# A change to a kernel

A Trainium2 kernel in raw Bass. Each change is traced through the code before it is run; then its result is given, and at the end why.

## The inputs

From the reference program:

~~~python
kernel_name = 'mk_prb_d1_jaxref_r4_5bc7a8'
_drawn_inputs = setup_inputs
def setup_inputs(seed: int=0):
    np.random.seed(seed)
    _w = jnp.asarray
    def _L0_attn_setup():
        import jax, jax.numpy as jnp
        import numpy as np
        D_MODEL = 256
        N_HEADS = 16
        D_HEAD = D_MODEL // N_HEADS
        WIN = 64
        NEG_INF = -1e+30
        def _band_mask(nb: int):
            ti = jnp.arange(WIN)[:, None]
            tj = jnp.arange(2 * WIN)[None, :]
            base = (tj >= ti + 1) & (tj <= ti + WIN)
            first = base & (tj >= WIN)
            rest = jnp.broadcast_to(base, (nb - 1, WIN, 2 * WIN))
            return jnp.concatenate([first[None], rest], axis=0)
        key = jax.random.key(seed)
        k1, k2, k3 = jax.random.split(key, 3)
        B, L = (4, 1024)
        x = jax.random.normal(k1, (B, L, D_MODEL), dtype=jnp.float32)
        w_qkv = jax.random.normal(k2, (D_MODEL, 3 * D_MODEL), dtype=jnp.float32) * (1.0 / np.sqrt(D_MODEL))
        w_out = jax.random.normal(k3, (D_MODEL, D_MODEL), dtype=jnp.float32) * (1.0 / np.sqrt(D_MODEL))
        return {'x': x, 'w_qkv': w_qkv, 'w_out': w_out}
    _L0_attn_in = _L0_attn_setup()
    def _L0_ffn_setup():
        import jax, jax.numpy as jnp
        import numpy as np
        E = 8
        K = 2
        CAP_FACTOR = 1.0
        key = jax.random.key(seed)
        k0, k1, k2, k3 = jax.random.split(key, 4)
        B, S, M, H = (4, 512, 256, 1024)
        x = jax.random.normal(k0, (B, S, M), jnp.float32)
        wg = jax.random.normal(k1, (M, E), jnp.float32) * 0.02
        w1 = jax.random.normal(k2, (E, M, H), jnp.float32) * 0.02
        b1 = jnp.zeros((E, H), jnp.float32)
        w2 = jax.random.normal(k3, (E, H, M), jnp.float32) * 0.02
        b2 = jnp.zeros((E, M), jnp.float32)
        return {'x': x, 'wg': wg, 'w1': w1, 'b1': b1, 'w2': w2, 'b2': b2}
    _L0_ffn_in = _L0_ffn_setup()
    _d = {'L0_attn_x': _L0_attn_in['x'], 'L0_attn_w_qkv': _L0_attn_in['w_qkv'], 'L0_attn_w_out': _L0_attn_in['w_out'], 'L0_ffn_wg': _L0_ffn_in['wg'], 'L0_ffn_w1': _L0_ffn_in['w1'], 'L0_ffn_b1': _L0_ffn_in['b1'], 'L0_ffn_w2': _L0_ffn_in['w2'], 'L0_ffn_b2': _L0_ffn_in['b2']}
    _x0 = _d['L0_attn_x']
    _d['L0_attn_x'] = jax.random.normal(jax.random.fold_in(jax.random.key(seed), 1), (4, 1024, 256), dtype=_x0.dtype)
    del _x0
    return _d
def setup_inputs(seed=0):
    import zlib
    import numpy as np
    out = dict(_drawn_inputs(seed))
    spreads = {'L0_ffn_b1': (0.0, 0.1), 'L0_ffn_b2': (0.0, 0.1)}
    factors = {}
    for name, (base, spread) in spreads.items():
        noise = np.random.default_rng([zlib.crc32(name.encode()), seed]).standard_normal(out[name].shape)
        drawn = base * np.exp(spread * noise) if base else spread * noise
        out[name] = jnp.asarray(drawn.astype(out[name].dtype))
    for name, factor in factors.items():
        out[name] = (out[name] * factor).astype(out[name].dtype)
    return out
~~~

## The kernel

This version passes the check below. Parts that the changes do not touch are left out, as marked.

~~~python
import concourse.bass as bass
from concourse import mybir
from contextlib import ExitStack
fp32 = mybir.dt.float32
fp32r = mybir.dt.float32r
bf16 = mybir.dt.bfloat16
u32 = mybir.dt.uint32
i32 = mybir.dt.int32
ALU = mybir.AluOpType
ACT = mybir.ActivationFunctionType
AX = mybir.AxisListType
P = 128
B, L, D = 4, 1024, 256
N = B * L
KD = D // P
NT = N // P
E, K, H = 8, 2, 1024
CAP = K * N // E
HC = H // P
ST = CAP // P
HALF = CAP // 2
NH, DH, WIN = 16, 16, 64
# ... lines 23 to 28 left out
def alone(eng, sem, value):
    eng.wait_ge(sem, value)
    eng.sem_inc(Mem.passed, 1)
def split_products(pe, out, pairs, n_start=True, n_stop=True):
    last, n = None, 3 * len(pairs)
# ... lines 34 to 39 left out
def norm_phase(nc, m, x, xn_dram, wg, b1, w_qkv, w_out, w1):
    G, C = 4, 4
    TURNS = NT // (G * C)
    ctx = ExitStack()
    with ctx:
        sb = lambda n, s, d: ctx.enter_context(nc.sbuf_tensor(n, s, d))
        sem = lambda n: ctx.enter_context(nc.semaphore(n))
        ps = lambda n: ctx.enter_context(nc.psum_tensor(n, [P, 512], fp32))
        each = lambda n: [sem(f"{n}{c}") for c in range(C)]
        xin = [sb(f"n_xin{c}", [P, TURNS * G, D], fp32) for c in range(C)]
        xnb = [sb(f"n_xn{c}", [P, TURNS * G, D], fp32) for c in range(C)]
        stats = sb("n_stats", [P, TURNS * C, G, 6], fp32)
        total, gap, spread, gap2, mean, var, std, rstd, shift = (
            sb(f"n_{n}", [P, TURNS * C, G], fp32)
            for n in ("total", "gap", "spread", "gap2", "mean", "var", "std", "rstd", "shift"))
        warm = sb("n_warm", [P, 512], bf16)
# ... lines 56 to 62 stand in the diff
        wgs = sb("n_wg", [P, KD, E], fp32)
        raw_b1 = sb("n_rawb1", [E * HC, P], fp32)
        psT = [ps(f"n_psT{i}") for i in range(4)]
        psL, psX, psB = ps("n_psL"), ps("n_psX"), ps("n_psB")
        x_in = [sem(f"n_x_in{i}") for i in range(TURNS * C)]
        norm_done, xn_out = each("n_norm_done"), sem("n_xn_out")
        wg_in, w_in, weights_in, warm_set = sem("n_wg_in"), sem("n_w_in"), sem("n_weights_in"), sem("n_warm_set")
# ... lines 70 to 75 stand in the diff
        xv = x.rearrange("b (t p) d -> p (b t) d", p=P)
        xnv = xn_dram.rearrange("(t p) d -> p t d", p=P)
        block = ctx.enter_context(nc.Block())
        TD = KD * C
        def normalise(eng, n, tiles):
            i, c = n // C, n % C
            for j in tiles:
                eng.tensor_scalar(xnb[c][:, i * G + j, :], xin[c][:, i * G + j, :], mean[:, n, j:j + 1], rstd[:, n, j:j + 1],
                                  ALU.subtract, ALU.mult).then_inc(norm_done[c], 1)
        @block.sync
        def _(sp):
            for i in range(TURNS):
                for c in range(C):
                    t = (i * C + c) * G
                    sp.dma_start(xin[c][:, i * G:(i + 1) * G, :], xv[:, t:t + G, :]).then_inc(x_in[i * C + c], 16)
            sp.dma_start(m.raw_qkv[:, :, :], w_qkv.rearrange("(k p) n -> p k n", p=P)).then_inc(weights_in, 16)
            sp.dma_start(m.raw_out[:, :, :], w_out.rearrange("(k p) n -> p k n", p=P)).then_inc(weights_in, 16)
            sp.dma_start(m.raw1[:, :, :], w1[0].rearrange("(k p) h -> p k h", p=P)).then_inc(weights_in, 16)
# ... lines 94 to 98 left out
            sp.wait_ge(weights_in, 48)
            sp.wait_ge(xn_out, 16 * TURNS * C)
        @block.gpsimd
        def _(pool):
            pool.memset(m.eye[:, :], 0.0).then_inc(made, 1)
# ... lines 104 to 113 stand in the diff
                pool.wait_ge(made, n)
                for first in range(2):
                    for s in range(2):
                        part = m.mask[s * WIN:(s + 1) * WIN, first, :]
                        pool.affine_select(out=part, in_=part, compare_op=ALU.is_ge, fill=NEG,
                                           base=-1 if sign == 1 else WIN, pattern=[[sign, 2 * WIN]],
                                           channel_multiplier=-sign).then_inc(made, 1)
# ... lines 121 to 126 stand in the diff
                ins.then_inc(chain, 1)
                dve.wait_ge(chain, value)
            def statistics(n):
                dve.wait_ge(x_in[n], 16)
                for j in range(G):
                    ins = dve.bn_stats(stats[:, n, j, :], xin[n % C][:, n // C * G + j, :])
                return ins
            def variances(q, ins):
                pair = slice(2 * q, 2 * q + 2)
# ... lines 136 to 145 left out
            def finish(q):
                pair = slice(2 * q, 2 * q + 2)
                dve.wait_ge(std_done, q + 1)
                dve.reciprocal(rstd[:, pair, :], std[:, pair, :]).then_inc(recip_done, 1)
                dve.wait_ge(recip_done, q + 1)
# ... lines 151 to 157 stand in the diff
            for q in range(PAIRS):
                statistics(2 * q)
                if q:
                    finish(q - 1)
                variances(q, statistics(2 * q + 1))
            finish(PAIRS - 1)
            dve.wait_ge(consts, 3)
# ... lines 165 to 170 stand in the diff
        def _(act):
            act.dma_start(wgs[:, :, :], wg.rearrange("(k p) e -> p k e", p=P)).then_inc(wg_in, 16)
            act.dma_start(raw_b1[:, :], b1.rearrange("e (c p) -> (e c) p", p=P)).then_inc(w_in, 16)
            act.sem_inc(xT_done, 4)
            act.sem_inc(lT_copied, 1)
            act.sem_inc(l_copied, 1)
            act.wait_ge(consts, 3)
            act.activation(warm_out[:, :], eps[:, :], ACT.Sqrt)
            def roots(q):
                pair = slice(2 * q, 2 * q + 2)
                act.wait_ge(var_done, q + 1)
                act.activation(std[:, pair, :], var[:, pair, :], ACT.Sqrt, bias=eps[:, 0:1]).then_inc(std_done, 1)
            def scaled(q):
                act.wait_ge(rstd_done, q + 1)
# ... lines 185 to 191 stand in the diff
                act.wait_ge(lT_done, i + 2)
                act.activation(lT[:, :], psL[:, :], ACT.Copy).then_inc(lT_copied, 1)
            def logits_in(i):
                act.wait_ge(l_done, i + 1)
                act.activation(m.logits[:, i * C * G:(i + 1) * C * G, :].rearrange("p (c j) e -> p j c e", c=C),
                               psX[:, :].rearrange("p (j c r) -> p j c r", j=G, c=C)[:, :, :, 0:E],
                               ACT.Copy).then_inc(l_copied, 1)
            roots(0)
            for n in range(TURNS * C):
# ... lines 201 to 210 stand in the diff
                if c == 1 and i:
                    logits_in(i - 1)
            logits_out(TURNS - 1)
            logits_in(TURNS - 1)
        @block.tensor
        def _(pe):
# ... lines 217 to 221 left out
            pe.wait_ge(consts, 3)
            pe.wait_ge(wg_in, 16)
            for i in range(TURNS):
                for c in range(C):
                    pe.wait_ge(norm_done[c], G * (i + 1))
                    pe.wait_ge(xT_done, i * TD + KD * (c + 1))
# ... lines 228 to 232 left out
                pe.wait_ge(xT_done, 4 + (i + 1) * TD)
# ... lines 234 to 245 left out
            pe.transpose(psB[:, 0:E * HC], raw_b1[:, :], m.eye[0:E * HC, 0:E * HC]).then_inc(b1_t, 1)
def route_phase(nc, m, xn_dram, w2, b2):
    C = K * NT
    ctx = ExitStack()
    with ctx:
        sb = lambda n, s, d: ctx.enter_context(nc.sbuf_tensor(n, s, d))
        sem = lambda n: ctx.enter_context(nc.semaphore(n))
# ... lines 253 to 288 stand in the diff
        sh_done = sem("r_sh_done")
        ex_done = sem("r_ex_done")
        oh_done = sem("r_oh_done")
# ... lines 292 to 307 stand in the diff
            sp.wait_ge(late_in, 16 * (1 + E))
            sp.wait_ge(item_free, 2 * 2 + UT)
            sp.dma_start(m.vs0[0:WIN, 1:UT, :], m.va0[WIN:P, 0:UT - 1, :]).then_inc(m.shift_in, 16)
# ... lines 311 to 353 stand in the diff
                                             psA[n % 2][:, :].rearrange("p (n t) -> p n t", t=WIN),
                                             ACT.Copy, scale=m.parity[:, s:s + 1])
                else:
                    ins = act.activation(m.k0[:, n // 2, WIN:WIN + UL], psA[n % 2][:, :], ACT.Copy)
                ins.then_inc(item_free, 1)
            for g in range(C // R):
# ... lines 360 to 383 stand in the diff
                w = slice(n % 2 * D + n // 2 * P, n % 2 * D + (n // 2 + 1) * P)
                split_products(pe, psA[n % 2][:, :],
                               [(m.wqkv_h[:, k, w], m.wqkv_l[:, k, w], xTh[:, k, :], xTl[:, k, :])
                                for k in range(KD)]).then_inc(item_done, 1)
            pe.matmul(tab_ps[:, 0:2 * E * ST], zeros[:, :], zeros[:, :], start=True, stop=False)
            for g in range(C // R):
                pe.wait_ge(item_free, 4 + g - 1)
                tile, vc = slice(g * P, (g + 1) * P), slice(2 * D, 3 * D)
                split_products(pe, psA[g % 2][:, 0:D],
                               [(xTh[:, k, tile], xTl[:, k, tile], m.wqkv_h[:, k, vc], m.wqkv_l[:, k, vc])
                                for k in range(KD)]).then_inc(item_done, 1)
# ... lines 395 to 400 left out
            pe.matmul(tab_ps[:, 0:2 * E * ST], zeros[:, :], zeros[:, :], start=False, stop=True).then_inc(tab_done, 1)
        @block.vector
        def _(dve):
            count = [0]
            def link(ins):
                count[0] += 1
                ins.then_inc(chain, 1)
# ... lines 408 to 470 stand in the diff
                                          ALU.mult, ALU.add))
def moe_phase(nc, m, xn_dram, w1, w2, y_dram):
    YR, FR = len(m.y_out), 4
    ctx = ExitStack()
    with ctx:
        sb = lambda n, s, d: ctx.enter_context(nc.sbuf_tensor(n, s, d))
        sem = lambda n: ctx.enter_context(nc.semaphore(n))
        ps = lambda n: ctx.enter_context(nc.psum_tensor(n, [P, 512], fp32))
        raw1, raw2, w1h, w1l = m.raw1, m.raw2, m.w1h, m.w1l
# ... lines 480 to 489 left out
        raw1_in, raw2_in, xnr_in = sem("m_raw1_in"), sem("m_raw2_in"), sem("m_xnr_in")
# ... lines 491 to 513 left out
        def _(sp):
# ... lines 515 to 533 left out
        def _(pool):
# ... lines 535 to 560 left out
        def _(act):
# ... lines 562 to 564 left out
            def x_high(e, groups):
# ... lines 566 to 588 left out
        def _(dve):
# ... lines 590 to 593 left out
            def x_low(e, groups):
# ... lines 595 to 626 left out
        def _(pe):
# ... lines 628 to 640 left out
            def body(e, last):
# ... lines 642 to 656 left out
                for s in range(ST):
# ... lines 658 to 660 left out
                    pe.wait_ge(yb_done, e * ST + s + 1)
# ... lines 662 to 667 left out
def attention_phase(nc, m, x, xn_dram, y_dram, out):
    UT = L // 2 // P
    UL = UT * P
    UB = UL // WIN
# ... lines 672 to 678 stand in the diff
        [("o", t) for t in range(UT)] + [("v", t) for t in range(UT)]
    NI = len(ITEMS)
    O_FIRST = 2 + 2 * KD
    PRO = NI - UT
    PARTS = {"x": UT, "q": 3 * KD, "k": 3 * KD, "o": 3 * KD, "v": 3 * KD}
# ... lines 684 to 687 left out
    for i, (kind, _) in enumerate(ITEMS):
# ... lines 689 to 694 left out
    PR, PTR, YG = 8, 8, 4
    GRP = 4
    ctx = ExitStack()
    with ctx:
        sb = lambda n, s, d: ctx.enter_context(nc.sbuf_tensor(n, s, d))
        sem = lambda n: ctx.enter_context(nc.semaphore(n))
        ps = lambda n: ctx.enter_context(nc.psum_tensor(n, [P, 512], fp32))
        two = lambda n: [sem(f"{n}{i}") for i in range(2)]
        xnr = m.xnr
        xTh, xTl = sb("a_xTh", [P, KD, UL], fp32r), sb("a_xTl", [P, KD, UL], fp32r)
        qz = [m.q0, sb("a_q1", [P, 2, UB, 2, WIN], fp32)]
        kT = [m.k0, sb("a_k1", [P, 2, WIN + UL], fp32)]
# ... lines 707 to 711 left out
        sums = sb("a_sums", [P, PR, BLK], fp32)
        rsum = sb("a_rsum", [P, PR, BLK], fp32)
# ... lines 714 to 720 left out
        psA = [ps("a_psA0"), ps("a_psA1")]
        psS = [ps(f"a_psS{i}") for i in range(3)]
        bank_of = (0, 1, 0, 2)
        psP = [ps("a_psP0"), ps("a_psP1")]
        psO = ps("a_psO")
        xn_in = sem("a_xn_in")
# ... lines 727 to 732 stand in the diff
        pv_done = sem("a_pv_done")
        o_even, o_free, o_high, o_low = (sem(f"a_o_{n}") for n in ("even", "free", "high", "low"))
        res_in, res_out = two("a_res_in"), two("a_res_out")
# ... lines 736 to 742 left out
        BS, HB = 2 * STEPS, NI
# ... lines 744 to 774 left out
        def _(sp):
            sp.sem_inc(xn_in, 32)
            sp.sem_inc(shift_in, 16)
            sp.dma_start(res[0][:, :, :], xv[:, 0:UT, :]).then_inc(res_in[0], 16)
            sp.dma_start(res[1][:, :, :], xv[:, UT:2 * UT, :]).then_inc(res_in[1], 16)
            def shifts(u):
                sp.dma_start(vs[u][0:WIN, 0:1, :], va[1 - u][WIN:P, UT - 1:UT, :]).then_inc(shift_in, 16)
                sp.dma_start(vs[u][0:WIN, 1:UT, :], va[u][WIN:P, 0:UT - 1, :]).then_inc(shift_in, 16)
                sp.dma_start(vs[u][WIN:P, :, :], va[u][0:WIN, :, :]).then_inc(shift_in, 16)
            def store(b, u, i, first, last):
                for j in (i - 1, i):
                    alone(sp, item_free[j % 2], count(b, u, j, first, last) + 1)
                sp.dma_start(ov[:, bass.ds(b * 2 * UT + (u - 1) * UT, UT), :], res[1 - u][:, :, :])\
                    .then_inc(res_out[1 - u], 16)
# ... lines 789 to 794 stand in the diff
                            .then_inc(xn_in, 16)
                    if not (first and u == 0):
                        store(b, u, O_FIRST + UT - 1, first, last)
                        if not end:
                            alone(sp, res_out[1 - u], 16 * (b + u))
                            sp.dma_start(res[1 - u][:, :, :], xv[:, bass.ds(b * 2 * UT + (u + 1) * UT, UT), :])\
# ... lines 801 to 805 left out
            def tail(b):
                for j in (NI - 2, NI - 1):
                    sp.wait_ge(item_free[j % 2], count(b, 1, j, False, True) + 1)
                sp.dma_start(ov[:, (UNITS - 1) * UT:UNITS * UT, :], res[1][:, :, :]).then_inc(res_out[1], 16)
# ... lines 810 to 813 left out
        def _(pool):
            slots = m.slots[:, :].rearrange("p (k t) -> p k t", k=K)
# ... lines 816 to 839 left out
        def _(act):
            def read_item(kind, j, u, n, bank):
# ... lines 842 to 846 left out
                elif kind == "q":
                    for s in range(2):
                        ins = act.activation(qz[u][:, j, :, s, :], psA[bank][:, :].rearrange("p (n t) -> p n t", n=UB),
# ... lines 850 to 856 left out
            def steps(b, ts, first, last):
                for t in ts:
# ... lines 859 to 867 left out
                    if g is not None and g % GRP == GRP - 1:
                        act.wait_ge(o_free, b * (BS // GRP) + g // GRP + 1)
                        act.activation(o_cols(oTh, g), of[:, g // GRP % 2, :, :], ACT.Copy).then_inc(o_high, 1)
                    for i, u, kind, j in ended(lagged(t, LAG_I, first), first, last):
                        if kind == "v" and j == 0:
                            act.wait_ge(shift_in, 48 * (b * 2 + u + 1))
                            if not (first and u == 0):
                                act.wait_ge(pv_done, (b * 2 + u) * (STEPS // GRP))
                        read_item(kind, j, (1 - u) % 2, count(b, u, i, first, last), i % 2)
                    if t < BS:
                        r = t % PR
                        for j in range(BLK):
                            act.wait_ge(max_done, (b * BS + t) * BLK + j + 1)
                            e = pr[:, r, j, :]
                            act.activation(e, e, ACT.Exp, scale=-1.0, bias=nmax[:, r, j:j + 1],
                                           accum_out=sums[:, r, j:j + 1]).then_inc(exp_done, 1)
            batches(act, lambda b, first, last: steps(b, range(BS), first, last),
                    lambda b: steps(b, range(BS, BS + LAG_O + 1), False, True))
        @block.vector
        def _(dve):
            def read_item(kind, j, u, n, bank, xh_count):
                if kind == "x":
                    dve.wait_ge(x_high, xh_count)
# ... lines 891 to 897 stand in the diff
                for t in ts:
                    if t < BS:
                        r = t % PR
                        if not (first and t < PR):
                            dve.wait_ge(t_done[t % 2], b * STEPS + (t - PR) // 2 + 1)
                        alone(dve, s_done, b * BS + t + 1)
                        for j in range(BLK):
                            band = 1 if t < STEPS and t // GRP % 2 == 0 and j == 0 else 0
                            dve.tensor_tensor_reduce(
                                out=pr[:, r, j, :], in0=psS[bank_of[t % 4]][:, j * P:(j + 1) * P],
# ... lines 908 to 916 stand in the diff
                        if not (first and g < PTR):
                            dve.wait_ge(pv_done, b * (BS // GRP) + (g - PTR) // GRP + 1)
                        dve.tensor_copy(pT[:, g % PTR, :, :].rearrange("p c q -> p (c q)"), psP[g % 2][:, :])\
# ... lines 920 to 927 left out
                    if g is not None and g < BS and g % 2 == 0:
# ... lines 929 to 931 left out
                        if i == 0:
                            dve.wait_ge(res_in[u], 16 * (b + (g // STEPS + 2) // 2))
                        dve.wait_ge(yg_in[i % YG], 16 * (ub * (K * UT // YG) + i // YG + 1))
                        if k == 1:
                            dve.wait_ge(acc, ub * K * UT + i)
# ... lines 937 to 961 left out
        def _(pe):
            def product(kind, j, u, n, bank, xn_count, o_count, parts):
# ... lines 964 to 974 left out
                for part in parts:
# ... lines 976 to 983 left out
                    xT = lambda low: xTl if low else xTh
# ... lines 985 to 992 left out
                if parts[-1] == PARTS[kind] - 1:
                    last.then_inc(item_done[bank], 1)
            for i in range(2):
                pe.sem_inc(item_done[i], PRO // 2)
            def scores(b, t, first):
                u, s = t // STEPS % 2, t % STEPS
                if s == 0:
# ... lines 1000 to 1005 stand in the diff
                for j in range(BLK):
                    blk = half * BLK + j
                    for i in range(2):
                        c = (s + i) % GRP
                        rows = slice(32 * c, 32 * c + 32)
                        ins = pe.matmul(psS[bank_of[(t + i) % 4]][:, j * P:(j + 1) * P],
                                        qz[u][rows, mt, blk, :, :].rearrange("p s t -> p (s t)"),
                                        kT[u][rows, mt, blk * WIN:blk * WIN + 2 * WIN], start=True, stop=True)
                        if j == BLK - 1:
                            ins.then_inc(s_done, 1)
            def steps(b, ts, first, last):
                for t in ts:
                    g = lagged(t, LAG_T, first)
                    if g is not None and g < BS:
                        pe.wait_ge(norm_done, (b * BS + g + 1) * BLK)
                        if not (first and g < 2):
                            pe.wait_ge(pT_done[g % 2], b * STEPS + g // 2)
                        for j in range(BLK):
                            ins = pe.transpose(psP[g % 2][:, j * P:(j + 1) * P], pr[:, g % PR, j, :], m.eye[:, :])
                        ins.then_inc(t_done[g % 2], 1)
                    g = lagged(t, LAG_V, first)
                    if g is not None and g < BS and g % GRP == GRP - 1:
# ... lines 1028 to 1035 left out
                        for j in range(BLK):
                            blk = half * BLK + j
                            v = (va if blk % 2 else vs)[g // STEPS % 2]
                            for c in range(GRP):
                                heads = slice(mt * P + 32 * c, mt * P + 32 * (c + 1))
                                ins = pe.matmul(psO[32 * c:32 * (c + 1), j * P:(j + 1) * P],
# ... lines 1042 to 1059 left out
def build(nc, x, w_qkv, w_out, wg, w1, b1, w2, b2, out):
    ctx = ExitStack()
    with ctx:
        sb = lambda n, s, d: ctx.enter_context(nc.sbuf_tensor(n, s, d))
        xn_dram = nc.dram_tensor("xn_scratch", (N, D), fp32, kind="Internal").ap()
# ... lines 1065 to 1067 left out
        m.eye = sb("eye", [P, P], fp32)
        m.mask = sb("mask", [P, 2, 2 * WIN], fp32)
        m.logits = sb("logits", [P, NT, E], fp32)
        m.wqkv_h, m.wqkv_l = sb("wqkv_h", [P, KD, 3 * D], fp32r), sb("wqkv_l", [P, KD, 3 * D], fp32r)
        m.wout_h, m.wout_l = sb("wout_h", [P, KD, D], fp32r), sb("wout_l", [P, KD, D], fp32r)
        m.gates = sb("gates", [P, K * NT], fp32)
        m.slots = sb("slots", [P, K * NT], u32)
        m.token_of = sb("token_of", [P, E * ST], u32)
        m.yb = sb("y", [P, 4, D], fp32)
        m.y_out = [ctx.enter_context(nc.semaphore(f"y_out{i}")) for i in range(4)]
        tiles, tokens = L // 2 // P, L // 2
        m.xnr, m.va0, m.vs0 = (sb(n, [P, tiles, D], fp32) for n in ("xnr", "va0", "vs0"))
# ... lines 1080 to 1082 left out
        m.shift_in = ctx.enter_context(nc.semaphore("shift_in"))
        with ExitStack() as inner:
            m.b1T = inner.enter_context(nc.sbuf_tensor("b1T", [P, E * HC], fp32))
            m.b2b = inner.enter_context(nc.sbuf_tensor("b2b", [P, E, D], fp32))
            m.raw1 = inner.enter_context(nc.sbuf_tensor("raw1", [P, KD, H], fp32))
            m.raw2 = inner.enter_context(nc.sbuf_tensor("raw2", [P, HC, D], fp32))
            m.w1h = inner.enter_context(nc.sbuf_tensor("w1h", [P, KD, H], fp32r))
# ... lines 1090 to 1095 stand in the diff
            moe_phase(nc, m, xn_dram, w1, w2, y_dram)
        attention_phase(nc, m, x, xn_dram, y_dram, out)
_INS = ['L0_attn_x', 'L0_attn_w_qkv', 'L0_attn_w_out', 'L0_ffn_wg', 'L0_ffn_w1', 'L0_ffn_b1', 'L0_ffn_w2',
# ... lines 1099 to 1114 left out
~~~

## The check

Each version is built for the chip and then run in the instruction-level simulator with its race detector on. The run must end, and the outputs must be finite and agree with the reference within bounds. A version can fail by a data race, a semaphore race, a deadlock, NaN or inf, wrong values, a read of memory that it has not written, or a refusal by the build. The simulator fills memory that was never written with NaN and refuses most reads of bytes that still belong to an earlier tile.

## Change 1, to the kernel above

~~~diff
--- before.py
+++ after.py
@@ -56,7 +56,10 @@
         warm_out = sb("n_warm_out", [P, 1], fp32)
         WARM = 20
         PAIRS = TURNS * C // 2
-        ON_DVE, ON_ACT, ON_POOL = ((0,), (0, 1)), ((1, 2), (2,)), (3,)
+        ROOTS_AT = (1, 3, 4)
+        ON_DVE = [((0,), (0, 1))] * (PAIRS - 1) + [((0, 1, 2), (0, 1, 2))]
+        ON_ACT = [((1, 2), (2,))] * (PAIRS - 1) + [((), (3,))]
+        ON_POOL = [((3,), (3,))] * (PAIRS - 1) + [((3,), ())]
         eps = sb("n_eps", [P, 1], fp32)
         xT = sb("n_xT", [P, C, KD, G * P], fp32)
         lT = sb("n_lT", [P, G * P], fp32)
@@ -70,6 +73,7 @@
         consts, made, chain = sem("n_consts"), sem("n_made"), sem("n_chain")
         var_done, std_done, rstd_done = sem("n_var_done"), sem("n_std_done"), sem("n_rstd_done")
         recip_done = sem("n_recip_done")
+        x0_high, x0_low, w_high = sem("n_x0_high"), sem("n_x0_low"), sem("n_w_high")
         t_done, xT_done = sem("n_t_done"), sem("n_xT_done")
         lT_done, lT_copied, l_done, l_copied = sem("n_lT_done"), sem("n_lT_copied"), sem("n_l_done"), sem("n_l_copied")
         b1_t = sem("n_b1_t")
@@ -104,10 +108,6 @@
             pool.wait_ge(made, 1)
             pool.affine_select(out=m.eye[:, :], in_=m.eye[:, :], compare_op=ALU.not_equal, fill=1.0,
                                base=0, pattern=[[-1, P]], channel_multiplier=1).then_inc(consts, 1)
-            for q in range(PAIRS):
-                pool.wait_ge(rstd_done, q + 1)
-                for n in (2 * q, 2 * q + 1):
-                    normalise(pool, n, ON_POOL)
             pool.memset(m.mask[:, :, :], 0.0).then_inc(made, 1)
             n = 2
             for sign in (1, -1):
@@ -121,6 +121,24 @@
                         n += 1
             pool.wait_ge(made, n)
             pool.memset(m.mask[:, 1, 0:WIN], NEG)
+            for q in range(PAIRS):
+                pool.wait_ge(rstd_done, q + 1)
+                for h in range(2):
+                    normalise(pool, 2 * q + h, ON_POOL[q][h])
+                if q == 0:
+                    pool.wait_ge(xT_done, 4 + KD)
+                    pool.tensor_copy(m.xTh0[:, :, :], xT[:, 0, :, :]).then_inc(x0_high, 1)
+                elif q == 1:
+                    pool.wait_ge(x0_high, 1)
+                    for k in range(KD):
+                        ins = pool.tensor_tensor(m.xTl0[:, k, :], xT[:, 0, k, :], m.xTh0[:, k, :].bitcast(fp32),
+                                                 ALU.subtract)
+                    ins.then_inc(x0_low, 1)
+                elif q == 2:
+                    pool.wait_ge(weights_in, 48)
+                    pool.tensor_copy(m.wqkv_h[:, :, :], m.raw_qkv[:, :, :]).then_inc(w_high, 1)
+                    pool.tensor_copy(m.wout_h[:, :, :], m.raw_out[:, :, :]).then_inc(w_high, 1)
+            pool.tensor_copy(m.w1h[:, :, :], m.raw1[:, :, :]).then_inc(w_high, 1)
         @block.vector
         def _(dve):
             def link(ins, value):
@@ -151,7 +169,7 @@
                 dve.scalar_tensor_tensor(shift[:, pair, :], mean[:, pair, :], -1.0, rstd[:, pair, :], ALU.mult, ALU.mult)\
                     .then_inc(rstd_done, 1)
                 for h in range(2):
-                    normalise(dve, 2 * q + h, ON_DVE[h])
+                    normalise(dve, 2 * q + h, ON_DVE[q][h])
             dve.memset(warm[:, :], 0.0).then_inc(warm_set, 1)
             dve.memset(eps[:, :], EPS).then_inc(consts, 1)
             dve.memset(psL[:, :], 0.0).then_inc(consts, 1)
@@ -165,6 +183,10 @@
             for s in range(2):
                 dve.tensor_reduce(m.parity[:, s:s + 1],
                                   m.eye[:, :].rearrange("p (g s d) -> p s g d", s=2, d=DH)[:, s], AX.XY, ALU.add)
+            for n, (low, raw, high_part) in enumerate([(m.wqkv_l, m.raw_qkv, m.wqkv_h), (m.wout_l, m.raw_out, m.wout_h),
+                                                       (m.w1l, m.raw1, m.w1h)]):
+                dve.wait_ge(w_high, n + 1)
+                dve.tensor_tensor(low[:, :, :], raw[:, :, :], high_part[:, :, :].bitcast(fp32), ALU.subtract)
             dve.wait_ge(b1_t, 1)
             dve.tensor_copy(m.b1T[:, :], psB[:, 0:E * HC])
         @block.scalar
@@ -185,7 +207,7 @@
                 for h in range(2):
                     n = 2 * q + h
                     i, c = n // C, n % C
-                    for j in ON_ACT[h]:
+                    for j in ON_ACT[q][h]:
                         act.activation(xnb[c][:, i * G + j, :], xin[c][:, i * G + j, :], ACT.Identity,
                                        scale=rstd[:, n, j:j + 1], bias=shift[:, n, j:j + 1]).then_inc(norm_done[c], 1)
             def logits_out(i):
@@ -201,10 +223,12 @@
                 i, c = n // C, n % C
                 if n % 2 == 0:
                     scaled(n // 2)
-                elif n + 1 < TURNS * C:
-                    roots(n // 2 + 1)
                 if c == 0 and i:
                     logits_out(i - 1)
+                if n in ROOTS_AT:
+                    roots(n // 2 + 1)
+                if n == C:
+                    act.wait_ge(x0_low, 1)
                 for k in range(KD):
                     act.wait_ge(t_done, (i + 1) * TD + c * KD + k + 1)
                     act.activation(xT[:, c, k, :], psT[c % 2 * 2 + k][:, :], ACT.Copy).then_inc(xT_done, 1)
@@ -253,36 +277,32 @@
         ps = lambda n: ctx.enter_context(nc.psum_tensor(n, [P, 512], fp32))
         t8 = lambda n: sb(n, [P, NT, E], fp32)
         tc = lambda n, d=fp32: sb(n, [P, C], d)
-        shifted, ex, score, tmp, tmp2 = t8("r_sh"), t8("r_ex"), t8("r_sc"), t8("r_t"), t8("r_t2")
-        red = sb("r_red", [P, NT], fp32)
+        shifted, ex, rest, tmp, tmp2 = t8("r_sh"), t8("r_ex"), t8("r_rest"), t8("r_t"), t8("r_t2")
+        warm = sb("r_warm", [P, 1], fp32)
+        top, second, den = (sb(f"r_{n}", [P, NT], fp32) for n in ("top", "second", "den"))
+        eid8 = sb("r_eid8", [P, K, NT], fp32)
         topv = sb("r_topv", [P, K, NT], fp32)
-        den = sb("r_den", [P, NT], fp32)
-        OH = sb("r_OH", [P, E, C], fp32)
-        OHb = sb("r_OHb", [P, E, C], bf16)
-        cum = sb("r_cum", [P, E, C], fp32)
-        pos8 = sb("r_pos8", [P, E, C], fp32)
-        ones_c = tc("r_ones")
-        eid, pos, valid, kept, slotf, dslot = tc("r_eid"), tc("r_pos"), tc("r_valid"), tc("r_kept"), tc("r_slotf"), tc("r_ds")
-        dint, aint, bint = tc("r_di", i32), tc("r_ai", i32), tc("r_bi", i32)
-        af, bf = tc("r_af", bf16), tc("r_bf", bf16)
+        OHb = sb("r_OHb", [P, C, E], bf16)
+        cum = sb("r_cum", [P, C, E], fp32)
+        pos8 = sb("r_pos8", [P, C, E], fp32)
+        keep = tc("r_keep")
+        pos, valid, kept, over, base = tc("r_pos"), tc("r_valid"), tc("r_kept"), tc("r_over"), tc("r_base")
+        dint, abint, abf = tc("r_di", i32), sb("r_abi", [P, 2, C], i32), sb("r_abf", [P, 2, C], fp32)
         tri = sb("r_tri", [P, P], bf16)
         ones = sb("r_onesb", [P, P], bf16)
         zeros = sb("r_zeros", [P, P], bf16)
-        iota_e = sb("r_iota_e", [P, E], fp32)
         iota_e8 = sb("r_iota_e8", [P, E], fp32)
         iota_p = sb("r_iota_p", [P, 1], fp32)
-        iota_t = sb("r_iota_t", [P, K, NT], bf16)
         iota_b = sb("r_iota_b", [P, P], bf16)
-        R = 16
+        R, PT = 16, 6
         ohB = sb("r_ohB", [P, 2, R, P], bf16)
         ohA = sb("r_ohA", [P, 2, R, E * ST], bf16)
         ohV = sb("r_ohV", [P, 2, R, 2, E * ST], bf16)
         tabp = sb("r_tabp", [P, E * ST], fp32)
         pre_ps, tot_ps, tab_ps = ps("r_pre"), ps("r_tot"), ps("r_tab")
         UT, UL = L // 2 // P, L // 2
-        xTh, xTl = sb("r_xTh", [P, KD, UL], fp32r), sb("r_xTl", [P, KD, UL], fp32r)
+        xTh, xTl = m.xTh0, m.xTl0
         psA = [ps(f"r_psA{i}") for i in range(2)]
-        xnr_in, x_high, x_low = sem("r_xnr_in"), sem("r_x_high"), sem("r_x_low")
         item_done, item_free = sem("r_item_done"), sem("r_item_free")
         consts = sem("r_consts")
         chain = sem("r_chain")
@@ -292,16 +312,14 @@
         sums_done = sem("r_sums")
         hot_a, hot_b, hot_tile, hot_place = (sem(f"r_hot_{n}") for n in ("a", "b", "tile", "place"))
         late_in = sem("r_late_in")
-        high, split = sem("r_high"), sem("r_split")
         hot_used = sem("r_hot_used")
         tab_done = sem("r_tab_done")
         block = ctx.enter_context(nc.Block())
+        CONSTS = 7
         assert C // R == UT
         wide = lambda t, g, n: t[:, g * R:(g + 1) * R].unsqueeze(2).broadcast_to([P, R, n])
-        to_split = [(m.raw_qkv, m.wqkv_h, m.wqkv_l), (m.raw_out, m.wout_h, m.wout_l), (m.raw1, m.w1h, m.w1l)]
         @block.sync
         def _(sp):
-            sp.dma_start(m.xnr[:, :, :], xn_dram.rearrange("(t p) d -> p t d", p=P)[:, 0:UT, :]).then_inc(xnr_in, 16)
             sp.dma_start(m.raw2[:, :, :], w2[0].rearrange("(c p) d -> p c d", p=P)).then_inc(late_in, 16)
             for e in range(E):
                 sp.dma_start(m.b2b[:, e, :], b2[e:e + 1, :].broadcast_to([P, D])).then_inc(late_in, 16)
@@ -311,43 +329,34 @@
             sp.dma_start(m.vs0[WIN:P, :, :], m.va0[0:WIN, :, :]).then_inc(m.shift_in, 16)
         @block.gpsimd
         def _(pool):
+            it = dict(allow_small_or_imprecise_dtypes=True)
+            pool.iota(iota_e8[:, :], pattern=[[1, E]], base=-E, channel_multiplier=0, **it).then_inc(consts, 1)
+            pool.iota(iota_p[:, :], pattern=[[1, 1]], base=0, channel_multiplier=1, **it).then_inc(consts, 1)
+            pool.memset(zeros[:, :], 0.0).then_inc(consts, 1)
+            pool.memset(ones[:, :], 1.0).then_inc(consts, 1)
+            pool.wait_ge(consts, 4)
+            pool.affine_select(out=tri[:, :], in_=zeros[:, :], compare_op=ALU.is_gt, fill=-1.0, base=0,
+                               pattern=[[1, P]], channel_multiplier=-1).then_inc(consts, 1)
+            pool.memset(keep[:, :], 1.0).then_inc(consts, 1)
+            pool.iota(iota_b[:, :], pattern=[[1, P]], base=0, channel_multiplier=0, **it).then_inc(consts, 1)
             pool.memset(m.k0[:, :, 0:WIN], 0.0)
             pool.memset(m.vs0[0:WIN, 0, :], 0.0)
-            pool.memset(zeros[:, :], 0.0).then_inc(consts, 1)
-            pool.memset(ones[:, :], 1.0).then_inc(consts, 1)
-            pool.memset(ones_c[:, :], 1.0).then_inc(consts, 1)
-            pool.wait_ge(consts, 3)
-            pool.affine_select(out=tri[:, :], in_=ones[:, :], compare_op=ALU.is_gt, fill=0.0, base=0,
-                               pattern=[[1, P]], channel_multiplier=-1).then_inc(consts, 1)
-            it = dict(allow_small_or_imprecise_dtypes=True)
-            pool.iota(iota_e[:, :], pattern=[[1, E]], base=0, channel_multiplier=0, **it).then_inc(consts, 1)
-            pool.iota(iota_e8[:, :], pattern=[[1, E]], base=-E, channel_multiplier=0, **it).then_inc(consts, 1)
-            pool.iota(iota_p[:, :], pattern=[[1, 1]], base=0, channel_multiplier=1, **it).then_inc(consts, 1)
-            pool.iota(iota_t[:, :, :], pattern=[[0, K], [1, NT]], base=0, channel_multiplier=0, **it).then_inc(consts, 1)
-            pool.iota(iota_b[:, :], pattern=[[1, P]], base=0, channel_multiplier=0, **it).then_inc(consts, 1)
-            for i, (raw, high_part, low_part) in enumerate(to_split):
-                pool.wait_ge(high, i + 1)
-                pool.tensor_tensor(low_part[:, :, :], raw[:, :, :], high_part[:, :, :].bitcast(fp32), ALU.subtract)\
-                    .then_inc(split, 1)
             for g in range(C // R):
                 pool.wait_ge(hot_a, g + 1)
                 if g >= 2:
                     pool.wait_ge(hot_used, g - 1)
-                pool.tensor_tensor(ohV[:, g % 2, :, 0, :], ohA[:, g % 2, :, :],
-                                   wide(iota_t[:, :, :].rearrange("p k t -> p (k t)"), g, E * ST), ALU.mult)\
-                    .then_inc(hot_tile, 1)
+                for r in range(PT):
+                    ins = pool.tensor_scalar(ohV[:, g % 2, r, 0, :], ohA[:, g % 2, r, :], float((g * R + r) % NT), 0.0,
+                                             ALU.mult, ALU.add)
+                ins.then_inc(hot_tile, 1)
         @block.scalar
         def _(act):
+            act.wait_ge(consts, 2)
+            act.activation(warm[:, :], iota_p[:, :], ACT.Exp, scale=0.0)
             act.wait_ge(sh_done, 1)
             act.activation(ex[:, :, :], shifted[:, :, :], ACT.Exp).then_inc(ex_done, 1)
-            for i, (raw, high_part, _) in enumerate(to_split):
-                act.activation(high_part[:, :, :], raw[:, :, :], ACT.Copy).then_inc(high, 1)
-                if i == 0:
-                    for k in range(KD):
-                        act.wait_ge(item_done, k + 1)
-                        act.activation(xTh[:, k, :], psA[k][:, :], ACT.Copy).then_inc(x_high, 1)
             for n in range(4):
-                act.wait_ge(item_done, KD + n + 1)
+                act.wait_ge(item_done, n + 1)
                 if n % 2 == 0:
                     for s in range(2):
                         ins = act.activation(m.q0[:, n // 2, :, s, :],
@@ -360,24 +369,19 @@
                 act.wait_ge(hot_a, g + 1)
                 if g >= 2:
                     act.wait_ge(hot_used, g - 1)
+                for r in range(PT, R):
+                    act.activation(ohV[:, g % 2, r, 0, :], ohA[:, g % 2, r, :], ACT.Copy, scale=float((g * R + r) % NT))
                 act.activation(ohV[:, g % 2, :, 1, :], ohA[:, g % 2, :, :], ACT.Copy, scale=iota_p[:, 0:1])\
                     .then_inc(hot_place, 1)
-                act.wait_ge(item_done, KD + 4 + g + 1)
+                act.wait_ge(item_done, 4 + g + 1)
                 act.activation(m.va0[:, g, :], psA[g % 2][:, 0:D], ACT.Copy).then_inc(item_free, 1)
         @block.tensor
         def _(pe):
-            pe.wait_ge(xnr_in, 16)
-            for k in range(KD):
-                for t in range(UT):
-                    last = pe.transpose(psA[k][:, t * P:(t + 1) * P], m.xnr[:, t, k * P:(k + 1) * P], m.eye[:, :])
-                last.then_inc(item_done, 1)
-            pe.wait_ge(consts, 9)
+            pe.wait_ge(consts, CONSTS)
             pe.wait_ge(oh_done, 1)
-            flat = OHb[:, :, :].rearrange("p e c -> p (e c)")
+            flat = OHb[:, :, :].rearrange("p c e -> p (c e)")
             pe.matmul(pre_ps[:, :], tri[:, :], flat, start=True, stop=True)
             pe.matmul(tot_ps[:, :], ones[:, :], flat, start=True, stop=True).then_inc(sums_done, 1)
-            pe.wait_ge(x_low, KD)
-            pe.wait_ge(split, 1)
             for n in range(4):
                 if n >= 2:
                     pe.wait_ge(item_free, n - 1)
@@ -408,63 +412,56 @@
                 dve.wait_ge(chain, count[0])
             tokb = lambda t: t.unsqueeze(2).broadcast_to([P, NT, E])
             expb = lambda t: t.unsqueeze(1).broadcast_to([P, NT, E])
-            link(dve.tensor_reduce(red[:, :], m.logits[:, :, :], AX.X, ALU.max))
-            dve.tensor_tensor(shifted[:, :, :], m.logits[:, :, :], tokb(red[:, :]), ALU.subtract).then_inc(sh_done, 1)
+            ids = expb(iota_e8[:, :])
+            hot = lambda k: OHb[:, k * NT:(k + 1) * NT, :]
+            link(dve.tensor_reduce(top[:, :], m.logits[:, :, :], AX.X, ALU.max))
+            ins = dve.tensor_tensor(shifted[:, :, :], m.logits[:, :, :], tokb(top[:, :]), ALU.subtract)
+            ins.then_inc(sh_done, 1)
+            dve.wait_ge(sh_done, 1)
+            dve.wait_ge(consts, 1)
+            link(dve.scalar_tensor_tensor(tmp[:, :, :], shifted[:, :, :], 0.0, ids, ALU.is_equal, ALU.mult))
+            link(dve.tensor_reduce(eid8[:, 0, :], tmp[:, :, :], AX.X, ALU.min))
+            link(dve.tensor_tensor(hot(0), ids, tokb(eid8[:, 0, :]), ALU.is_equal))
             dve.wait_ge(ex_done, 1)
-            link(dve.tensor_reduce(red[:, :], ex[:, :, :], AX.X, ALU.add))
-            link(dve.reciprocal(red[:, :], red[:, :]))
-            link(dve.tensor_tensor(score[:, :, :], ex[:, :, :], tokb(red[:, :]), ALU.mult))
-            dve.wait_ge(consts, 9)
-            for k in range(K):
-                link(dve.tensor_reduce(topv[:, k, :], score[:, :, :], AX.X, ALU.max))
-                link(dve.tensor_tensor(tmp[:, :, :], score[:, :, :], tokb(topv[:, k, :]), ALU.is_equal))
-                link(dve.tensor_tensor(tmp2[:, :, :], tmp[:, :, :], expb(iota_e8[:, :]), ALU.mult))
-                link(dve.tensor_reduce(red[:, :], tmp2[:, :, :], AX.X, ALU.min))
-                oh = OH[:, :, k * NT:(k + 1) * NT].rearrange("p e t -> p t e")
-                link(dve.tensor_tensor(oh, expb(iota_e8[:, :]), tokb(red[:, :]), ALU.is_equal))
-                if k == 0:
-                    link(dve.scalar_tensor_tensor(score[:, :, :], oh, -4.0, score[:, :, :], ALU.mult, ALU.add))
-            dve.tensor_copy(OHb[:, :, :], OH[:, :, :]).then_inc(oh_done, 1)
-            for k in range(KD):
-                dve.wait_ge(x_high, k + 1)
-                dve.tensor_tensor(xTl[:, k, :], psA[k][:, :], xTh[:, k, :].bitcast(fp32), ALU.subtract)\
-                    .then_inc(x_low, 1)
-            link(dve.tensor_tensor(den[:, :], topv[:, 0, :], topv[:, 1, :], ALU.add))
-            link(dve.reciprocal(den[:, :], den[:, :]))
-            link(dve.tensor_tensor(topv[:, :, :], topv[:, :, :], den[:, :].unsqueeze(1).broadcast_to([P, K, NT]),
-                                   ALU.mult))
-            link(dve.tensor_tensor(pos8[:, :, :], OH[:, :, :],
-                                   iota_e[:, :].unsqueeze(2).broadcast_to([P, E, C]), ALU.mult))
-            link(dve.tensor_reduce(eid[:, :], pos8[:, :, :].rearrange("p e c -> p c e"), AX.X, ALU.add))
+            link(dve.scalar_tensor_tensor(rest[:, :, :], hot(0), -4.0, ex[:, :, :], ALU.mult, ALU.add))
+            link(dve.tensor_reduce(second[:, :], rest[:, :, :], AX.X, ALU.max))
+            link(dve.tensor_tensor(tmp[:, :, :], rest[:, :, :], tokb(second[:, :]), ALU.is_equal))
+            link(dve.tensor_tensor(tmp2[:, :, :], tmp[:, :, :], ids, ALU.mult))
+            link(dve.tensor_reduce(eid8[:, 1, :], tmp2[:, :, :], AX.X, ALU.min))
+            dve.tensor_tensor(hot(1), ids, tokb(eid8[:, 1, :]), ALU.is_equal).then_inc(oh_done, 1)
+            link(dve.tensor_scalar(den[:, :], second[:, :], 1.0, None, ALU.add))
+            link(dve.reciprocal(topv[:, 0, :], den[:, :]))
+            link(dve.tensor_tensor(topv[:, 1, :], second[:, :], topv[:, 0, :], ALU.mult))
             dve.wait_ge(sums_done, 1)
-            tot = tot_ps[:, :].rearrange("p (e c) -> p e c", e=E)
+            flat = lambda t: t.rearrange("p c e -> p (c e)")
+            dve.wait_ge(consts, CONSTS)
+            tot = tot_ps[:, :].rearrange("p (c e) -> p c e", e=E)
             for e in range(E):
-                ins = dve.tensor_tensor_scan(cum[:, e, :], ones_c[:, :], tot[:, e, :], 0.0, ALU.mult, ALU.add)
+                ins = dve.tensor_tensor_scan(cum[:, :, e], keep[:, :], tot[:, :, e], 0.0, ALU.mult, ALU.add)
             link(ins)
-            link(dve.tensor_tensor(pos8[:, :, :], cum[:, :, :], tot, ALU.subtract))
-            link(dve.tensor_tensor(cum[:, :, :], pos8[:, :, :],
-                                   pre_ps[:, :].rearrange("p (e c) -> p e c", e=E), ALU.add))
-            link(dve.tensor_tensor(pos8[:, :, :], cum[:, :, :], OH[:, :, :], ALU.mult))
-            link(dve.tensor_reduce(pos[:, :], pos8[:, :, :].rearrange("p e c -> p c e"), AX.X, ALU.add))
-            link(dve.tensor_scalar(valid[:, :], pos[:, :], float(CAP), None, ALU.is_lt))
-            link(dve.tensor_tensor(m.gates[:, :], topv[:, :, :].rearrange("p k t -> p (k t)"), valid[:, :], ALU.mult))
-            link(dve.tensor_tensor(kept[:, :], pos[:, :], valid[:, :], ALU.mult))
-            link(dve.scalar_tensor_tensor(slotf[:, :], eid[:, :], float(CAP), kept[:, :], ALU.mult, ALU.add))
-            link(dve.tensor_copy(m.slots[:, :], slotf[:, :]))
-            link(dve.tensor_scalar(valid[:, :], valid[:, :], -2.0 * E * CAP, 2.0 * E * CAP, ALU.mult, ALU.add))
-            link(dve.tensor_tensor(dslot[:, :], slotf[:, :], valid[:, :], ALU.add))
-            link(dve.tensor_copy(dint[:, :], dslot[:, :]))
-            link(dve.tensor_single_scalar(aint[:, :], dint[:, :], 7, ALU.arith_shift_right))
-            link(dve.tensor_single_scalar(bint[:, :], dint[:, :], P - 1, ALU.bitwise_and))
-            link(dve.tensor_copy(af[:, :], aint[:, :]))
-            link(dve.tensor_copy(bf[:, :], bint[:, :]))
+            link(dve.tensor_tensor(flat(pos8[:, :, :]), flat(cum[:, :, :]), pre_ps[:, :], ALU.add))
+            link(dve.tensor_tensor(cum[:, :, :], pos8[:, :, :], OHb[:, :, :], ALU.mult))
+            link(dve.tensor_reduce(pos[:, :], cum[:, :, :], AX.X, ALU.add))
+            dve.tensor_scalar(over[:, :], pos[:, :], float(CAP), 2.0 * E * CAP, ALU.is_ge, ALU.mult)
+            link(dve.scalar_tensor_tensor(base[:, :], eid8[:, :, :].rearrange("p k t -> p (k t)"), float(CAP), pos[:, :],
+                                          ALU.mult, ALU.add))
+            link(dve.scalar_tensor_tensor(dint[:, :], base[:, :], float(E * CAP), over[:, :], ALU.add, ALU.add))
+            dve.tensor_single_scalar(abint[:, 0, :], dint[:, :], 7, ALU.arith_shift_right)
+            link(dve.tensor_single_scalar(abint[:, 1, :], dint[:, :], P - 1, ALU.bitwise_and))
+            link(dve.tensor_copy(abf[:, :, :], abint[:, :, :]))
             for g in range(C // R):
                 if g >= 2:
                     dve.wait_ge(hot_used, g - 1)
                 dve.tensor_tensor(ohA[:, g % 2, :, :], iota_b[:, 0:E * ST].unsqueeze(1).broadcast_to([P, R, E * ST]),
-                                  wide(af, g, E * ST), ALU.is_equal).then_inc(hot_a, 1)
+                                  wide(abf[:, 0, :], g, E * ST), ALU.is_equal).then_inc(hot_a, 1)
                 dve.tensor_tensor(ohB[:, g % 2, :, :], iota_b[:, :].unsqueeze(1).broadcast_to([P, R, P]),
-                                  wide(bf, g, P), ALU.is_equal).then_inc(hot_b, 1)
+                                  wide(abf[:, 1, :], g, P), ALU.is_equal).then_inc(hot_b, 1)
+            link(dve.tensor_scalar(valid[:, :], pos[:, :], float(CAP), None, ALU.is_lt))
+            dve.tensor_tensor(m.gates[:, :], topv[:, :, :].rearrange("p k t -> p (k t)"), valid[:, :], ALU.mult)
+            link(dve.tensor_tensor(kept[:, :], pos[:, :], valid[:, :], ALU.mult))
+            link(dve.scalar_tensor_tensor(base[:, :], eid8[:, :, :].rearrange("p k t -> p (k t)"), float(CAP), kept[:, :],
+                                          ALU.mult, ALU.add))
+            link(dve.tensor_scalar(m.slots[:, :], base[:, :], float(E * CAP), None, ALU.add))
             dve.wait_ge(tab_done, 1)
             link(dve.tensor_copy(tabp[:, :], tab_ps[:, E * ST:2 * E * ST]))
             link(dve.scalar_tensor_tensor(m.token_of[:, :], tab_ps[:, 0:E * ST], float(P), tabp[:, :],
@@ -672,7 +669,7 @@
     BLK = 4
     STEPS = NH // 2 * UB // BLK
     UNITS = B * 2
-    LAG_T, LAG_C, LAG_V, LAG_O = 3, 4, 5, 6
+    LAG_T, LAG_C, LAG_V, LAG_O = 4, 5, 6, 7
     LAG_I = 1
     LAG_Y = 5
     ITEMS = [("x", 0), ("x", 1), ("q", 0), ("k", 0), ("q", 1), ("k", 1)] + \
@@ -727,6 +724,7 @@
         item_done, item_free = two("a_item_done"), two("a_item_free")
         x_high = sem("a_x_high")
         shift_in = m.shift_in
+        halo_in = sem("a_halo_in")
         s_done = sem("a_s_done")
         max_done, exp_done, rsum_done, norm_done = (sem(f"a_{n}") for n in ("max", "exp", "rsum", "norm"))
         t_done, pT_done = two("a_t_done"), two("a_pT_done")
@@ -789,6 +787,10 @@
             def body(b, first, last):
                 for u in range(2):
                     end = last and u == 1
+                    if not end:
+                        if not (first and u == 0):
+                            alone(sp, s_done, (b * 2 + u) * STEPS)
+                        sp.dma_start(kT[1 - u][:, :, 0:WIN], kT[u][:, :, UL:UL + WIN]).then_inc(halo_in, 16)
                     if not last:
                         alone(sp, item_done[1], count(b, u, 1, first, last) + 1)
                         sp.dma_start(xnr[:, :, :], xnv[:, bass.ds(b * 2 * UT + (u + 2) * UT, UT), :])\
@@ -891,7 +893,6 @@
                     dve.tensor_tensor(xTl[:, j, :], psA[bank][:, :], xTh[:, j, :].bitcast(fp32), ALU.subtract)\
                         .then_inc(item_free[bank], 1)
                 elif kind == "k":
-                    dve.tensor_copy(kT[u][:, j, 0:WIN], kT[1 - u][:, j, UL:UL + WIN])
                     dve.wait_ge(item_done[bank], n + 1)
                     dve.tensor_copy(kT[u][:, j, WIN:WIN + UL], psA[bank][:, :]).then_inc(item_free[bank], 1)
             def steps(b, ts, first, last):
@@ -908,9 +909,10 @@
                                 in1=m.mask[:, band, :], scale=-(DH ** -0.5), scalar=BIG,
                                 op0=ALU.add, op1=ALU.min, accum_out=nmax[:, r, j:j + 1]).then_inc(max_done, 1)
                     g = lagged(t, 1, first)
-                    if g is not None and g < BS:
+                    if g is not None and g < BS and g % 2 == 1:
+                        pair = slice((g - 1) % PR, (g - 1) % PR + 2)
                         dve.wait_ge(exp_done, (b * BS + g + 1) * BLK)
-                        dve.reciprocal(rsum[:, g % PR, :], sums[:, g % PR, :]).then_inc(rsum_done, 1)
+                        dve.reciprocal(rsum[:, pair, :], sums[:, pair, :]).then_inc(rsum_done, 2)
                     g = lagged(t, LAG_C, first)
                     if g is not None and g < BS:
                         dve.wait_ge(t_done[g % 2], b * STEPS + g // 2 + 1)
@@ -1000,6 +1002,8 @@
                     for i in (O_FIRST - 2, O_FIRST - 1):
                         pe.wait_ge(item_free[i % 2], i // 2 + 1 if first and t == 0 else
                                    count(b, t // STEPS - 1, i, first, False) + 1)
+                    if not (first and t == 0):
+                        pe.wait_ge(halo_in, 16 * (b * 2 + t // STEPS))
                 if not (first and t == 0):
                     pe.wait_ge(max_done, (b * BS + t - 1) * BLK)
                 mt, half = s // (2 * GRP), s // GRP % 2
@@ -1090,6 +1094,8 @@
             m.w1l = inner.enter_context(nc.sbuf_tensor("w1l", [P, KD, H], fp32r))
             with ExitStack() as early:
                 m.raw_qkv = early.enter_context(nc.sbuf_tensor("raw_qkv", [P, KD, 3 * D], fp32))
+                m.xTh0 = early.enter_context(nc.sbuf_tensor("xTh0", [P, KD, L // 2], fp32r))
+                m.xTl0 = early.enter_context(nc.sbuf_tensor("xTl0", [P, KD, L // 2], fp32r))
                 m.raw_out = early.enter_context(nc.sbuf_tensor("raw_out", [P, KD, D], fp32))
                 norm_phase(nc, m, x, xn_dram, wg, b1, w_qkv, w_out, w1)
                 route_phase(nc, m, xn_dram, w2, b2)
~~~

### Trace

1. Hunks in order.
 - Norm constants: `ROOTS_AT`, and per-pair `ON_DVE`/`ON_ACT`/`ON_POOL`.
 - Semaphores `x0_high`, `x0_low`, `w_high` are added.
 - Pool: mask work moves ahead of normalising. Pool then fills `m.xTh0`, `m.xTl0`, `wqkv_h`, `wout_h`, `w1h`.
 - DVE: the low weight parts. ACT: `roots` moves, and `wait_ge(x0_low, 1)` is added at n = 4.
 - Route: new tiles, `OHb` becomes [P, C, E], `CONSTS = 7`. The `xnr` load, transposes and splits go, item counts drop by KD, `tri` becomes negative, and slot arithmetic is rewritten.
 - Attention: lags become 4, 5, 6, 7. The K halo moves from DVE to an SP DMA with `halo_in`, and reciprocals go in pairs.
 - Build: `xTh0`, `xTl0`, 4 KiB per partition each.

2. Normalise split. TURNS = 2, PAIRS = 4. Pairs 0..2 give DVE 0, ACT 1,2, Pool 3, then DVE 0,1, ACT 2, Pool 3. The last gives DVE 0,1,2 with Pool 3, then DVE 0,1,2 with ACT 3. Each chunk gets four increments, as `G * (i + 1)` needs.

3. Can turn 1 increments of `norm_done[c]` meet the turn 0 wait for 4? Chunks 4,5 need `roots(2)`, at n = 3. ACT is past its copies for n = 0..2 there, so PE has passed the waits for c = 0,1. Chunks 6,7 need `roots(3)`, now at n = 4, after the copies for n = 3, so PE has passed c = 2,3. The ACT order closes it.

4. Pool q = 0 waits `xT_done` 4 + KD = 6: ACT's initial 4 plus chunk 0's two copies. Pool's own tile of chunk 0 is issued before that wait, so there is no circle. `xT[:, 0]` is rewritten at n = 4, after `act.wait_ge(x0_low, 1)`. Pool reaches that increment at q = 1 with `rstd_done` 2, which needs only `roots(1)` from n = 1. Chunk 0 is tiles 0..3, 512 tokens, which matches `[P, KD, L // 2]`.

5. Weights. Pool waits `weights_in` 48, so all three loads are in, raw1 included. `w_high` reaches 1, 2, 3 in Pool's order, and DVE waits `n + 1` for each. SP issued those loads before any wait on norms. The block boundary replaces the removed `split` and `x_low` waits in PE.

6. Space: the two new tiles add 8 KiB. Norm's big buffers are 64 KiB for xin/xnb and 16 KiB for xT, with weights and biases near 70 KiB. That is under about 208 KiB.

7. Route constants: e8, p, zeros, ones make 4, tri 5, keep 6, iota_b 7. This equals `CONSTS`. `wait_ge(consts, 1)` covers iota_e8, and ACT's wait for 2 covers iota_p. `tri` is 0 where i > p and -1 elsewhere, so `pre_ps` is minus the count over p >= i. Adding it to the inclusive `cum` gives the exclusive position. The sign is right.

8. Top-2. `shifted == 0` times (e - 8), reduced by min, gives the first maximum. `rest` lowers it by 4. The second is found likewise. Gates are 1/(1+s) and s/(1+s), equal to normalised softmax since exp(0) = 1. `hot(1)` has no `link`, but DVE's `sums_done` wait depends on PE's `oh_done` wait.

9. Positions. `base` = (e-8)*1024 + pos, and adding 8192 restores e*1024 + pos. Dropped tokens get 16384 more, so the tile index is at least 128, outside 0..63. `over` and `abint[:, 0]` complete before the linked later instructions on the same engine, whose queue the Trainium skill's "PSUM — Partial Sum Buffer" page calls strict FIFO. The late `slots` equals e*CAP + kept, as before. fp32 is exact here.

10. `ohV` tile row: Pool writes r = 0..5, ACT 6..15, both with value c % 32. ACT's ten writes precede `hot_place`. PE's waits there are left out. Both semaphores existed for the two halves before, so the combined matmul needs both.

11. Item counts: ACT waits 1..4, then 4+g+1. PE produces 4 then 4. `item_free` totals 8, as SP's `2 * 2 + UT` wants. The removed `m.xnr` contents served only the removed transposes, as moe has its own `xnr_in`.

12. Reciprocal pairs. g odd: at t = 2, g = 1, slots 0,1, increment 2. Middle: t = 8, g = 7, slots 6,7. Non-first t = 0: g = -1, slots 6,7, wait b*128. Tail t = 32: g = 31. Slot reuse at distance 8 is guarded by `t_done`, which follows normalisation.

13. Halo DMA hazards. STEPS = 16. In unit n, SP waits `s_done` 16n, so all scores of unit n-1, which read `kT[1-u]`, are complete.
 - Is the source tail written? `s_done` 16 needs scores(14), which waited `max_done` 13*4, so DVE is past its early k items.
 - Is the source overwritten too soon? PE at unit n+1 waits `halo_in` 16(n+1) before its scores. DVE waits `s_done` for that step before any k item of unit n+1. Both directions are ordered. The last unit issues none, and no later unit reads one.
 - The first DMA reads route's `k0`, past a block boundary.

14. Can two halo DMAs share the wait for 16(n+1)? Halo n+1 is issued once `s_done` is 16(n+1), which does not itself follow PE's halo wait. SP also has waits in lines 801-805, left out, presumably ahead of the shifts that read `va`; v items finish at the end of the unit. Whether PE has issued scores(16) by then depends on left-out lines. The printed lines show no certain race, but this stays the weakest place.

15. Lags. DVE at t copies t-5, transposed at PE step t-1. An even g gets its reciprocal at t = g+2, before its transpose at g+4. For `pT`, DVE waits for the group of t-13, finished at PE step t-4 or earlier. The last group of a unit reaches ACT at step 22, seven after 15. Earlier items have 8+24 = 32 of 80 parts, and o parts begin at step 24. The placement lines are left out, and nothing printed closes a circle. The tail runs LAG_O + 1 = 8 steps.

16. Weighing: arithmetic, counts and buffer orders all close. The riskiest new access is the halo DMA, closed by `alone(sp, s_done, ...)` and PE's `halo_in` wait, with the shared count of `halo_in` as the residual risk. The forecast is a pass, with a semaphore race as the main alternative.

Verdict before the run: it passes the check (chance of passing: 66 in 100).

### Result

The version passed the check. It also gave the right result on a Trainium2 chip.

## Why change 1 passed

A near version failed with a data race:

~~~text
RaceCondition: Single-core race (core 0)
WRITE(n_std) without proper synchronization with prior op READ(n_std) which is DVE instruction #75, but this WRITE is only synchronized with DVE instructions through #74.
Prior Instruction I-240 : DVE Reciprocal wait:S[n_std_done]>=4 out=[dt.float32@n_rstd_set+24:[[32, 128], [1, 8]]] in=[dt.float32@n_std_set+24:[[32, 128], [1, 8]]]  update:S[n_recip_done]++1
Current Instruction I-313 : ACT Activation wait:S[n_var_done]>=4 out=[dt.float32@n_std_set+24:[[32, 128], [1, 8]]] in=[dt.float32@n_var_set+24:[[32, 128], [1, 8]], dt.float32@n_eps_set:[[1, 128], [1, 1]], 1, 0] func=ActivationFunctionType.Sqrt  update:S[n_std_done]++1
~~~

From that version to this one:

~~~diff
--- before.py
+++ after.py
@@ -57,4 +57,5 @@
         WARM = 20
         PAIRS = TURNS * C // 2
+        ROOTS_AT = (1, 3, 4)
         ON_DVE = [((0,), (0, 1))] * (PAIRS - 1) + [((0, 1, 2), (0, 1, 2))]
         ON_ACT = [((1, 2), (2,))] * (PAIRS - 1) + [((), (3,))]
@@ -225,5 +226,5 @@
                 if c == 0 and i:
                     logits_out(i - 1)
-                if n % 2 == (0 if c == 0 and i else 1) and n + 2 - n % 2 < TURNS * C:
+                if n in ROOTS_AT:
                     roots(n // 2 + 1)
                 if n == C:
~~~

The easy place to break was the schedule of `roots(n // 2 + 1)` on ACT. `roots(0)` runs before the loop. `ROOTS_AT = (1, 3, 4)` then gives `roots(1)`, `roots(2)`, `roots(3)`, so each pair of `std` is written once, before its only reciprocal.

The near version's condition is true at n = 1, 3, 4 and 5. At n = 4 it compares with 0 and 6 < 8. At n = 5 it compares with 1 and again 6 < 8. Both call `roots(3)`. Both calls wait for `var_done` 4, which stays met, and neither waits for `recip_done`. The second write to `std[:, 6:8, :]` is therefore unordered with DVE's reciprocal of those elements.

The message names this pair: I-240, the Reciprocal waiting `n_std_done` >= 4, and I-313, the Sqrt activation waiting `n_var_done` >= 4, both at `n_std_set+24`. Pair 3 starts at 6 * 4 = 24 elements. That I-313 is the n = 5 call is likely; the message gives no n.

The deciding rule comes from the code and the message: a rewrite of what another engine has read needs a wait that covers the earlier read, or must not exist. Harm on a chip from the near version: not run.

The trace in hindsight. The forecast was right. Steps 3 and 4 place `roots(1)`, `roots(2)` and `roots(3)` at n = 1, 3 and 4, but never ask whether each pair is rooted only once, the risk that the near version shows.

Step 9's support is weak: it rests on "strict FIFO", while the Vector engine page says a same-engine read after write needs a semaphore or an intervening operation. `link` on `base` and on `abint[:, 1, :]` supplies the wait.

Steps 10, 14 and 15 rest on left-out lines, step 15 also on assumed item placement. The checker reported no race for step 14's `halo_in` doubt; the printed lines alone do not close it.

To carry over. When a helper call in an unrolled loop moves to another trip, list every trip on which its condition holds and the argument it passes; a repeated argument rewrites a buffer that another engine may still be reading.
